# A change to a kernel

A Trainium2 kernel in raw Bass. Each change is traced through the code before it is run; then its result is given, and at the end why.

## The inputs

From the reference program:

~~~python
kernel_name = 'mk_gnn_resnorm_d4_gnn_r32_5e09a2'
~~~

The reference program's inputs, by name, type and shape:

~~~text
x: float32 [3125, 128]
src: int32 [50000]
dst: int32 [50000]
edge_attr_128: float32 [50000, 128]
L0_gnn_u: float32 [1, 64]
L0_gnn_W1a: float32 [256, 256]
L0_gnn_b1a: float32 [256]
L0_gnn_W1b: float32 [256, 256]
L0_gnn_b1b: float32 [256]
L0_gnn_W2a: float32 [384, 256]
L0_gnn_b2a: float32 [256]
L0_gnn_W2b: float32 [256, 128]
L0_gnn_b2b: float32 [128]
L1_gnn_W1: float32 [128, 128]
L1_gnn_att_src1: float32 [4, 32]
L1_gnn_att_dst1: float32 [4, 32]
L1_gnn_b1: float32 [128]
L1_gnn_W2: float32 [128, 128]
L1_gnn_att_src2: float32 [1, 128]
L1_gnn_att_dst2: float32 [1, 128]
L1_gnn_b2: float32 [128]
L2_gnn_Ws0: float32 [128, 256]
L2_gnn_Wn0: float32 [128, 256]
L2_gnn_b0: float32 [256]
L2_gnn_Ws1: float32 [256, 256]
L2_gnn_Wn1: float32 [256, 256]
L2_gnn_b1: float32 [256]
L2_gnn_Ws2: float32 [256, 128]
L2_gnn_Wn2: float32 [256, 128]
L2_gnn_b2: float32 [128]
L3_gnn_mlp_w: float32 [128, 128]
L3_gnn_mlp_b: float32 [128]
L3_gnn_scale: float32 [128]
~~~

## The kernel

This version passes the check below. Parts that the changes do not touch are left out, as marked.

~~~python
from contextlib import ExitStack
import concourse.bass as bass
from concourse import mybir
F32 = mybir.dt.float32
BF16 = mybir.dt.bfloat16
I32 = mybir.dt.int32
ALU = mybir.AluOpType
ACT = mybir.ActivationFunctionType
AX_X = mybir.AxisListType.X
P = 128
N_NODES, N_EDGES, D = 3125, 50000, 128
NB = -(-N_EDGES // P)
NT = 26
NODES = NT * P
S = NB + NT - 1
# ... lines 16 to 18 left out
CH = 98
NCH = 4
BCH = S // 4
COLS = 416
NCOL = NODES // COLS
PAD_NODE = NODES - 1
RING_GROUPS = {"mlp": 12, "sage0": 13, "sage1": 13, "sage2": 13}
RING_FIRST = {"mlp": 9, "sage0": 0, "sage1": 0, "sage2": 0}
# ... lines 27 to 29 left out
EPS = 1e-5
HEADS = 4
assert NG % UNROLL == 0 and UNROLL % 2 == 0 and S % (2 * G) == 0 and NCH * CH >= NB and NCOL * COLS == NODES and S <= 512 and NT * P > N_NODES + 1
assert all(n > LAG + 1 and NB + RING_FIRST[k] <= 16 * n * G for k, n in RING_GROUPS.items())
WEIGHTS = {"W1a": (2, 256), "W1bT": (2, 256), "W2a": (3, 256), "W2b": (2, 128), "gW1": (1, 128), "gW2": (1, 128),
# ... lines 35 to 42 stand in the diff
        out[name] = at
# ... lines 44 to 50 stand in the diff
SUMS = {"mlp": 2 * P + 1, "gat1": D + 2 * HEADS, "gat2": D + 2, "sage0": P, "sage1": 2 * P, "sage2": P, "pool": 2 * D}
# ... lines 52 to 60 stand in the diff
NPACK = -(-NT // 4)
TERMS = (384, 448)
def fills_read(upto, who):
    return sum(f[2] == who for f in FILLS[:upto])
def packs(per):
    return [list(range(a, min(a + per, NT))) for a in range(0, NT, per)]
SAGE = ["sage0", "sage1", "sage2"]
SQUARED = ["mlp", "gat1", "gat2", "sage0", "sage1", "sage2", "pool"]
SUMMED_ON_DVE = ["mlp", "gat1", "gat2", "sage1", "pool"]
def ring_counts():
    out, had = {}, [0] * max(RING_GROUPS.values())
    for k, n in RING_GROUPS.items():
        for j in range(NBG):
            had[j % n] += 16 * min(G, NB - j * G)
# ... lines 75 to 81 stand in the diff
        def sem(name):
            return ctx.enter_context(nc.semaphore(name))
        table = {k: nc.dram_tensor(f"table_{k}", (NODES, ROW[k]), F32, kind="Internal").ap() for k in PASSES}
        neg_rows = nc.dram_tensor("neg_rows", (S, P), BF16, kind="Internal").ap()
        rel_rows = nc.dram_tensor("rel_rows", (S, P), BF16, kind="Internal").ap()
        ps = ctx.enter_context(nc.psum_tensor("ps", [P, 8, 512], F32))
        big = sb("big", [P, 6, NODES])
        x_sb = sb("x_sb", [P, NT, D])
        xT = sb("xT", [P, NODES])
# ... lines 91 to 97 stand in the diff
        iota_i = sb("iota_i", [P, S], I32)
        iota = sb("iota", [P, S])
        part_i = sb("part_i", [P, 1], I32)
        part = sb("part", [P, 1])
        src_idx = sb("src_idx", [P, S], I32)
        dst_rel = sb("dst_rel", [P, S])
        last_rel = sb("last_rel", [P, S])
        tile_i = sb("tile_i", [1, S], I32)
        block_i = sb("block_i", [1, S], I32)
        slot_i = {"mlp": sb("slot_mlp", [1, S], I32), "sage": sb("slot_sage", [1, S], I32)}
        neg_one = sb("neg_one", [P, 1])
        src_block = sb("src_block", [P, NB], I32)
        zeros = sb("zeros", [1, 512])
        adst = sb("adst", [P, NT, 3 * HEADS], BF16)
        Wc = sb("Wc", [P, 2, 256])
        bc = sb("bc", [1, 256])
        gcat = {"gat1": sb("gcat1", [P, D + 2 * HEADS]), "gat2": sb("gcat2", [P, D + 2])}
        att_block = sb("att_block", [P, 2 * HEADS])
        head_mask = sb("head_mask", [P, HEADS])
        small = sb("small", [P, 8, NT * HEADS])
        stat = sb("stat", [P, 3, NT])
        inv_row = sb("inv_row", [P, NT])
# ... lines 120 to 157 left out
        sum_T = big[:, 0:3, :]
        def sum_rows(k):
            at = lo if k == "sage2" else 0
            return part_of_big(at, NT * SUMS[k]).rearrange("p (t f) -> p t f", t=NT)
        spare = big[:, 2, :]
        node_sums = ps[:, 0:7, :].rearrange("p a n -> p (a n)")[:, 0:NODES].rearrange("p (t f) -> p t f", t=NT)
        slot_f = {"mlp": ea_sb[0:1, 0, :, :].rearrange("p g e -> p (g e)")[:, 0:S], "sage": s_run[0:1, 0, 0:S]}
        over = {"mlp": ea_sb[0:1, 1, :, :].rearrange("p g e -> p (g e)")[:, 0:S], "sage": s_run[0:1, 1, 0:S]}
        big_rows = big[:, 3:5, :].rearrange("p a n -> p (a n)").rearrange("p (t f) -> p t f", t=NT)
        y_flat = y_sb[:, :, :].rearrange("p t f -> p (t f)")
        turned = y_flat[:, 0:2048].rearrange("p (b g f) -> p b g f", b=2, g=G)
        hp = y_flat[:, 2048:3072].rearrange("p (b n) -> p b n", b=2)
        hidden = h_sb[:, :, :].rearrange("p t f -> p (t f)")[:, 0:8 * COLS].rearrange("p (k u n) -> p k u n", k=2, u=4)
        flags = y_sb[0:1, :, :].rearrange("p t f -> p (t f)")
        def neg_node(m):
            return hidden[:, 0, m, :]
        def pos_node(m):
            return hidden[:, 1, m, :]
        def weight(name, c, m0=0, m=None):
# ... lines 177 to 185 stand in the diff
            return row.unsqueeze(1).to_broadcast([P, NT, D])
        def pick(t):
            return slice(t * P, (t + 1) * P)
        def pack_columns(u):
            tiles = packs(4)[u]
            return slice(tiles[0] * D, (tiles[-1] + 1) * D)
        edges_loaded, weights_loaded, x_loaded = sem("edges_loaded"), sem("weights_loaded"), sem("x_loaded")
# ... lines 193 to 203 left out
        fill_done, read_by = sem("fill_done"), {"act": sem("read_by_act"), "dve": sem("read_by_dve")}
# ... lines 205 to 215 left out
        y_half, y_made, row_summed = sem("y_half"), sem("y_made"), sem("row_summed")
        squares_summed = sem("squares_summed")
        sums_scaled = sem("sums_scaled")
        edges_weighed, loops_weighed, loops_added, attended = (
            sem("edges_weighed"), sem("loops_weighed"), sem("loops_added"), sem("attended"))
        totals_bounded, totals_inverted = sem("totals_bounded"), sem("totals_inverted")
        negative_ready, positive_ready = sem("negative_ready"), sem("positive_ready")
        agg_scaled = sem("agg_scaled")
        slots_ready, sums_read = sem("slots_ready"), sem("sums_read")
        ring_filled = [sem(f"ring_filled{q}") for q in range(max(RING_GROUPS.values()))]
# ... lines 226 to 231 stand in the diff
        edge_product, pre_ready, parts_ready, elu_ready = (
            sem("edge_product"), sem("pre_ready"), sem("parts_ready"), sem("elu_ready"))
        neg_loaded = [sem("neg_loaded0"), sem("neg_loaded1")]
        rel_loaded = [sem("rel_loaded0"), sem("rel_loaded1")]
        squares_ready, term_done, heads_turned = sem("squares_ready"), sem("term_done"), sem("heads_turned")
# ... lines 237 to 283 left out
        def _(sp):
            sp.dma_start(edges_in[0:CH, :], edges_i).then_inc(edges_loaded, 16)
            sp.dma_start(xT[:, :], xT_in).then_inc(x_loaded, 16)
            def write_parts(to, rows_sb, per, ready):
                units = packs(per)
                for i in range(TABLE_PARTS):
# ... lines 290 to 292 left out
                    sp.dma_start(to[:, tiles, :], rows_sb[:, tiles, :]).then_inc(table_written, 16)
# ... lines 294 to 345 left out
            for u, tiles in enumerate(packs(4)):
                sp.wait_ge(x_ready, 3 * NPACK + u + 1)
# ... lines 348 to 353 left out
        def _(pool):
# ... lines 355 to 357 left out
            def gather_pass(k, *freed):
                to, loaded = [rows[:, 0], rows[:, 1]], gathered
# ... lines 360 to 391 left out
        def _(pe):
# ... lines 393 to 400 left out
            def fill(name, u):
                n = FIRST_FILL[name] + u
                if n >= RING:
                    who = FILLS[n - RING][2]
                    pe.wait_ge(read_by[who], fills_read(n - RING + 1, who))
                return ps[:, n % RING, :]
            def row_products(name, per, width, terms, bias, wait_for=None):
                for u, tiles in enumerate(packs(per)):
                    bank = fill(name, u)
                    if wait_for:
                        wait_for(tiles)
                    for i, t in enumerate(tiles):
                        to = bank[:, i * width:(i + 1) * width]
                        for n, (act, w) in enumerate(terms):
                            mm = pe.matmul(to, act[:, pick(t)], w, start=(n == 0),
                                           stop=(n == len(terms) - 1 and bias is None))
                        if bias is not None:
                            mm = pe.matmul(to, ones[0:1, :], bias, start=False, stop=True)
                    mm.then_inc(fill_done, 1)
            def column_products(name, terms_of):
                for c in range(NCOL):
                    at = slice(c * COLS, (c + 1) * COLS)
                    for m in range(2):
                        bank = fill(name, 2 * c + m)
                        terms = terms_of(m)
                        for n, (w, act) in enumerate(terms):
                            mm = pe.matmul(bank[:, 0:COLS], w, act[:, at], start=(n == 0), stop=(n == len(terms) - 1))
                        mm.then_inc(fill_done, 1)
            def turn_rows(name, of, ready, before=0):
                for u, tiles in enumerate(packs(4)):
                    bank = fill(name, u)
                    pe.wait_ge(ready, before + u + 1)
# ... lines 433 to 439 stand in the diff
            pe.wait_ge(read_by["dve"], fills_read(FIRST_FILL["Wc"], "dve"))
            for n, k in enumerate((0, 1, 3)):
                for c in range(NCH):
                    mm = pe.matmul(ps[:, 2 + n, 0:S], edges_f[0:CH, k, c, :], sel[0:CH, c, :],
                                   start=(c == 0), stop=(c == NCH - 1))
                mm.then_inc(cols_moved, 1)
            for q in range(4):
                at = slice(q * BCH, (q + 1) * BCH)
                for n, k in enumerate((1, 2)):
                    for c in range(NCH):
                        pe.matmul(ps[0:BCH, 5 + q % 2, n * P:(n + 1) * P], sel[0:CH, c, at], edges_f[0:CH, k, c, :],
                                  start=(c == 0), stop=(c == NCH - 1))
                mm = pe.matmul(ps[0:BCH, 5 + q % 2, 2 * P:2 * P + 1], moved[0:NT - 1, at], ones[0:NT - 1, 0:1],
# ... lines 453 to 457 left out
            for m in range(2):
                bank = fill("Wc", m)
# ... lines 460 to 463 left out
            bank = fill("Wc", 2)
            for k in range(2):
                pe.matmul(bank[0:1, 0:256], weight("b1b", 0, k, 1), weight("W2a", 1 + k), start=(k == 0), stop=False)
            pe.wait_ge(read_by["dve"], fills_read(FIRST_FILL["Wc"] + 2, "dve"))
# ... lines 468 to 491 left out
            pe.wait_ge(read_by["dve"], fills_read(FIRST_FILL["mT"], "dve"))
# ... lines 493 to 499 left out
            for m in range(2):
                for u, tiles in enumerate(packs(4)):
                    bank = fill("mT", 7 * m + u)
# ... lines 503 to 505 left out
            for u, tiles in enumerate(packs(4)):
                bank = fill("flag", u)
# ... lines 508 to 510 left out
            pe.wait_ge(read_by["act"], fills_read(FIRST_FILL["hid0"], "act"))
# ... lines 512 to 515 left out
            def wait_for_hidden(tiles):
                pe.wait_ge(hid0_ready, 2 * -(-(tiles[-1] + 1) * P // COLS))
# ... lines 518 to 520 left out
            pe.wait_ge(read_by["act"], fills_read(FIRST_FILL["h1"], "act"))
            row_products("h1", 3, D + 2 * HEADS, [(xT, gcat["gat1"][:, :])], None)
            def softmax_pass(k):
# ... lines 524 to 528 left out
                def take(x, b):
# ... lines 530 to 534 left out
                    for j in range(G):
                        if heads:
                            mm = pe.transpose(ps[:, 2 + b, j * P:(j + 1) * P], rows[:, b, j, 0:D], ident[:, :])
                        else:
                            to = ps[:, b, j * P:(j + 1) * P]
# ... lines 540 to 616 left out
            pe.wait_ge(read_by["act"], fills_read(FIRST_FILL["gT"], "act"))
            softmax_pass("gat1")
            turn_rows("gT", lambda t: y_sb[:, t, :], g1_ready)
            pe.wait_ge(read_by["act"], fills_read(FIRST_FILL["h2"], "act"))
            row_products("h2", 3, D + 2, [(big[:, 3, :], gcat["gat2"][:, :])], None)
            pe.wait_ge(read_by["act"], fills_read(FIRST_FILL["x2T"], "act"))
# ... lines 623 to 629 left out
            def sum_pass(k):
# ... lines 631 to 633 left out
                for g in range(NG):
# ... lines 635 to 640 left out
                    def row(j, half):
                        return ring[:, bass.ds(slots_of[j], 1), half * P:(half + 1) * P].rearrange("p o f -> p (o f)")
                    for j in range(G):
                        to = node_sums[:, bass.ds(tiles[j], 1), :].rearrange("p o f -> p (o f)")
                        mm = pe.matmul(to, onehot[:, b, j, :], row(j, 0), start=False, stop=False, skip_group_check=True)
                    if k == "sage1":
                        if g:
                            pe.wait_ge(accumulated, sums_before(k) + G * g)
# ... lines 649 to 663 stand in the diff
            pe.wait_ge(agg_scaled, 2 * NPACK)
            for c in range(NCOL):
                at = slice(c * COLS, (c + 1) * COLS)
                for m in range(2):
                    bank = fill("sh1", 2 * c + m)
                    pe.matmul(bank[:, 0:COLS], weight("Ws1", 0, m * P, P), big[:, 4, at], start=True, stop=False)
                    for t in range(at.start // P, -(-at.stop // P)):
                        lo, hi = max(at.start, t * P), min(at.stop, (t + 1) * P)
                        pe.matmul(bank[:, lo - at.start:hi - at.start], (h_sb if m == 0 else y_sb)[:, t, 0:P],
                                  ident[:, lo - t * P:hi - t * P], start=False, stop=False)
                    pe.matmul(bank[:, 0:COLS], weight("Ws1", 1, m * P, P), big[:, 5, at], start=False, stop=True)\
# ... lines 675 to 686 stand in the diff
                pe.wait_ge(agg3_ready, u + 1)
                for i, t in enumerate(tiles):
                    mm = pe.transpose(bank[:, i * P:(i + 1) * P], y_sb[:, t, :], ident[:, :])
                mm.then_inc(fill_done, 1)
# ... lines 691 to 699 stand in the diff
            links = [0]
            def link(ins):
                links[0] += 1
# ... lines 703 to 709 stand in the diff
            fills = [0]
            def filled(name, u):
                n = FIRST_FILL[name] + u
                act.wait_ge(fill_done, n + 1)
                return ps[:, n % RING, :]
            def copy_rows(name, per, width, to, func=ACT.Copy):
                for u, tiles in enumerate(packs(per)):
                    bank = filled(name, u)[:, 0:len(tiles) * width].rearrange("p (t f) -> p t f", f=width)
                    act.activation(to[:, tiles[0]:tiles[-1] + 1, 0:width], bank, func).then_inc(read_by["act"], 1)
            def copy_turned(name, to):
                for u, tiles in enumerate(packs(4)):
                    bank = filled(name, u)
                    act.activation(to[:, tiles[0] * P:(tiles[-1] + 1) * P], bank[:, 0:len(tiles) * P], ACT.Copy)\
                       .then_inc(read_by["act"], 1)
            low = big[:, 0:2, :].rearrange("p a n -> p (a n)").rearrange("p (t f) -> p t f", t=NT)
            wide = big[:, 3:5, :].rearrange("p a n -> p (a n)").rearrange("p (t f) -> p t f", t=NT)
            def square_distances(k, x, b, values):
                if not early(x, 2):
                    act.wait_ge(summed, base[k] + x - 1)
                for j in range(G):
                    ins = act.activation(onehot[:, b, j, :], iota[:, 0:P], ACT.Square,
                                         bias=values[:, bass.ds(x * G + j, 1)], scale=-1.0)
                ins.then_inc(squares_ready, 1)
# ... lines 733 to 743 left out
            act.activation(mean, zeros, ACT.Copy, scale=0.0).then_inc(acc_zeroed, 1)
            def exponentials_of_hidden(g):
# ... lines 746 to 748 left out
                act.activation(halves[g % 2], pre(g % 2), ACT.Relu, scale=-1.0).then_inc(parts_ready, 1)
                act.wait_ge(parts_ready, 2 * g + 1)
                act.activation(halves[g % 2], halves[g % 2], ACT.Exp, scale=-1.0).then_inc(parts_ready, 1)
# ... lines 752 to 761 left out
            for u, tiles in enumerate(packs(4)):
                act.activation(flags[:, tiles[0] * P:(tiles[-1] + 1) * P],
                               filled("flag", u)[0:1, 0:len(tiles) * P], ACT.Copy).then_inc(read_by["act"], 1)
            low_bias = small[:, 0, 0:2]
            link(act.mul(low_bias, weight("b2a", 0), -1.0))
            def low_exp(u):
                act.wait_ge(hid0_parts, 2 * u + 1)
                act.activation(neg_node(u % 4), neg_node(u % 4), ACT.Exp, scale=-1.0).then_inc(hid0_parts, 1)
            for c in range(NCOL):
                for m in range(2):
                    u = 2 * c + m
                    bank = filled("hid0", u)
                    if u >= 4:
                        act.wait_ge(hid0_ready, u - 3)
                    act.activation(neg_node(u % 4), bank[:, 0:COLS], ACT.Relu, bias=low_bias[:, m:m + 1],
                                   scale=-1.0).then_inc(hid0_parts, 1)
# ... lines 778 to 780 left out
            def norm(n):
                for u in range(NPACK):
                    act.wait_ge(centered, (n - 1) * NPACK + u + 1)
                    at = pack_columns(u)
                    act.activation(spare[:, at], y_flat[:, at], ACT.Square).then_inc(squared, 1)
                act.wait_ge(var_ready, n)
                act.activation(stat[:, 1, :], stat[:, 2, :], ACT.Sqrt).then_inc(rooted, 1)
# ... lines 788 to 790 left out
            def softmax_pass(k):
# ... lines 792 to 811 left out
                def exponentials(x, b):
# ... lines 813 to 815 left out
                    act.activation(gaps[:, b, 0, :], rise[:, b, :], ACT.Relu).then_inc(gaps_split, 1)
                    act.activation(gaps[:, b, 1, :], rise[:, b, :], ACT.Relu, scale=-1.0).then_inc(gaps_split, 1)
                    act.wait_ge(gaps_split, 2 * (at + x + 1))
                    act.activation(gaps[:, b], gaps[:, b], ACT.Exp, scale=-1.0).then_inc(exp_ready, 1)
# ... lines 820 to 836 left out
            for step in range(NPACK + 1):
                if step < NPACK:
                    at = pack_columns(step)
                    act.wait_ge(attended, step + 1)
                    act.activation(spare[:, at], y_flat[:, at], ACT.Relu, scale=-1.0).then_inc(negative_ready, 1)
                if step:
                    at = pack_columns(step - 1)
                    act.wait_ge(negative_ready, step)
                    act.activation(spare[:, at], spare[:, at], ACT.Exp, scale=-1.0).then_inc(g_low, 1)
            copy_turned("gT", big[:, 3, :])
            copy_rows("h2", 3, D + 2, h_sb)
            softmax_pass("gat2")
            norm(2)
            copy_turned("x2T", xT)
            def relu_columns(name, bias, to):
                for c in range(NCOL):
                    for m in range(2):
                        bank = filled(name, 2 * c + m)
                        act.activation(big[:, to + m, c * COLS:(c + 1) * COLS], bank[:, 0:COLS], ACT.Relu,
                                       bias=weight(bias, 0)[:, m:m + 1]).then_inc(read_by["act"], 1)
            def mark_pass(k):
                for g in range(NG):
                    square_distances(k, g, g % 2, dst_rel)
# ... lines 860 to 866 stand in the diff
            copy_rows("p2", 4, D, h_sb)
            mark_pass("sage2")
            norm(3)
            softmax_pass("pool")
# ... lines 871 to 878 stand in the diff
            links = [0]
            def link(ins):
                links[0] += 1
                ins.then_inc(dve_link, 1)
# ... lines 883 to 885 left out
            link(dve.memset(ones[:, :], 1.0))
# ... lines 887 to 892 left out
            link(dve.tensor_scalar(ends[:, :], iota[:, 0:NT], float(P), float(P), ALU.mult, ALU.add))
            for c in range(NCH):
                dve.tensor_scalar(chunk_part[:, c:c + 1], part[:, :], float(c * CH), None, ALU.add)
                ins = dve.tensor_scalar(below[0:CH, c, :], ends[0:CH, :], edges_f[0:CH, 1, c, P - 1:P], None, ALU.is_gt)
            ins.then_inc(below_ready, 1)
# ... lines 898 to 902 left out
            dve.tensor_copy(tile_i[:, :], ps[0:1, 1, 0:S])
            dve.tensor_scalar(tile_f[:, :], ps[:, 1, 0:S], float(P), None, ALU.mult)
            link(dve.tensor_tensor(block_f[:, :], iota[:, :], ps[:, 1, 0:S], ALU.subtract))
            dve.tensor_copy(block_i[:, :], block_f[0:1, :])
            for c in range(NCH):
                ins = dve.tensor_scalar(sel[0:CH, c, :], block_f[0:CH, :], chunk_part[0:CH, c:c + 1], None, ALU.is_equal)
            ins.then_inc(sel_ready, 1)
            def find_slots(k):
                n = RING_GROUPS[{"mlp": "mlp", "sage": "sage0"}[k]] * G
# ... lines 912 to 914 left out
                for m in (8, 4, 2, 1):
                    link(dve.tensor_scalar(over[k], slot_f[k], float(m * n), float(-m * n), ALU.is_ge, ALU.mult))
                    link(dve.tensor_tensor(slot_f[k], slot_f[k], over[k], ALU.add))
                dve.tensor_copy(slot_i[k][:, :], slot_f[k]).then_inc(slots_ready, 1)
            def filled(name, u):
# ... lines 920 to 926 stand in the diff
                                  spread("b1a").unsqueeze(1).to_broadcast([P, len(tiles), 256]), ALU.add)\
                   .then_inc(read_by["dve"], 1)
            dve.wait_ge(cols_moved, 1)
            dve.tensor_copy(src_idx[:, 0:S], ps[:, 2, 0:S]).then_inc(src_ready, 1)
            dve.wait_ge(cols_moved, 3)
            dve.tensor_tensor(dst_rel[:, :], ps[:, 3, 0:S], tile_f[:, :], ALU.subtract)
            link(dve.tensor_copy(moved_last, ps[:, 4, 0:S]))
            link(dve.tensor_tensor(last_f[:, :], ps[:, 3, 0:S], moved_last, ALU.not_equal))
            link(dve.scalar_tensor_tensor(last_rel[:, :], dst_rel[:, :], 1.0, last_f[:, :], ALU.add, ALU.mult))
            link(dve.tensor_scalar(last_rel[:, :], last_rel[:, :], -1.0, None, ALU.add))
            dve.drain().then_inc(tables_ready, 1)
            for q in range(4):
                dve.wait_ge(rows_moved, q + 1)
                bank = ps[0:BCH, 5 + q % 2, :]
                link(dve.tensor_scalar(tile_col[0:BCH, q:q + 1], bank[:, 2 * P:2 * P + 1], float(P), None, ALU.mult))
                link(dve.tensor_copy(row_f[0:BCH, q, 0, :], bank[:, P:2 * P]))
                link(dve.tensor_tensor(row_f[0:BCH, q, 0, :], bank[:, 0:P], row_f[0:BCH, q, 0, :], ALU.not_equal))
                dve.tensor_scalar(row_b[0:BCH, q, 0, :], row_f[0:BCH, q, 0, :], NEG, None, ALU.mult)
                ins = dve.tensor_scalar(row_b[0:BCH, q, 1, :], bank[:, 0:P], tile_col[0:BCH, q:q + 1], None,
                                        ALU.subtract)
                ins.then_inc(rows_ready_parts, 1)
# ... lines 948 to 950 left out
            for i in range(2):
                dve.tensor_scalar(att_block[:, i * HEADS:(i + 1) * HEADS], head_mask[:, :],
                                  weight("att1", 0, i, 1), None, ALU.mult).then_inc(terms_built, 1)
            dve.wait_ge(terms_built, 2)
            dve.sem_inc(att_built, 1)
            for m in range(2):
                dve.tensor_copy(Wc[:, m, :], filled("Wc", m)[:, 0:256]).then_inc(read_by["dve"], 1)
            dve.tensor_copy(bc[:, :], filled("Wc", 2)[0:1, 0:256]).then_inc(read_by["dve"], 1)
            dve.tensor_copy(gcat["gat1"][:, D:D + 2 * HEADS], filled("att", 0)[:, 0:2 * HEADS])\
               .then_inc(read_by["dve"], 1)
            dve.tensor_copy(gcat["gat2"][:, D:D + 2], filled("att", 1)[:, 0:2]).then_inc(read_by["dve"], 1)
# ... lines 962 to 966 left out
            def adding(k, g, tiles, bank_of, acc):
                def add(j):
                    to = acc(tiles[j])
# ... lines 970 to 972 left out
                    dve.tensor_tensor(to, to, bank_of(j), ALU.add).then_inc(accumulated, 1)
# ... lines 974 to 982 left out
            def add_node_terms(g):
# ... lines 984 to 987 left out
                for j in range(G):
                    ins = dve.tensor_tensor(pre(g % 2)[:, j:j + 1, :], pre(g % 2)[:, j:j + 1, :],
                                            ring_of("mlp")[:, bass.ds(slots_of[j], 1), :], ALU.add)
                ins.then_inc(pre_ready, 1)
# ... lines 992 to 1017 left out
            dve.sem_inc(mean_ready, 1)
            dve.wait_ge(x_rows_loaded, 16)
            for c in range(NCOL):
# ... lines 1021 to 1025 left out
                for m in range(2):
                    u = 2 * c + m
                    dve.wait_ge(hid0_parts, 2 * (u + 1))
                    dve.wait_ge(read_by["act"], fills_read(FIRST_FILL["hid0"] + u + 1, "act"))
# ... lines 1030 to 1034 left out
            def of_pack(u):
                return slice(packs(4)[u][0], packs(4)[u][-1] + 1)
            def bank_rows(name, u):
                return filled(name, u)[:, 0:len(packs(4)[u]) * D].rearrange("p (t f) -> p t f", f=D)
            def pause(u):
# ... lines 1040 to 1045 left out
            def norm(n, *makers):
                first = (n - 1) * NPACK
                def sum_rows_of(u):
                    dve.wait_ge(y_made, first + u + 1)
                    dve.tensor_reduce(stat[:, 0, of_pack(u)], y_sb[:, of_pack(u), :], AX_X, ALU.add)\
                       .then_inc(row_summed, 1)
                def center(u):
                    dve.wait_ge(row_summed, first + u + 1)
                    dve.scalar_tensor_tensor(y_sb[:, of_pack(u), :], per_node(stat[:, 0, of_pack(u)]), 1.0 / D,
                                             y_sb[:, of_pack(u), :], ALU.mult, ALU.subtract).then_inc(centered, 1)
                def sum_squares(u):
                    dve.wait_ge(squared, first + u + 1)
                    dve.tensor_reduce(stat[:, 2, of_pack(u)], spare.rearrange("p (t f) -> p t f", t=NT)[:, of_pack(u), :],
                                      AX_X, ALU.add).then_inc(squares_summed, 1)
                in_packs(*makers, sum_rows_of, center, pause, sum_squares)
                dve.wait_ge(squares_summed, first + NPACK)
                dve.tensor_scalar(stat[:, 2, :], stat[:, 2, :], 1.0 / D, EPS, ALU.mult, ALU.add).then_inc(var_ready, 1)
                dve.wait_ge(rooted, n)
                link(dve.reciprocal(stat[:, 0, :], stat[:, 1, :]))
                for u in range(NPACK):
                    dve.scalar_tensor_tensor(x_sb[:, of_pack(u), :], y_sb[:, of_pack(u), :], -1.0,
                                             per_node(stat[:, 0, of_pack(u)]), ALU.mult, ALU.mult).then_inc(x_ready, 1)
                dve.wait_ge(x_ready, first + NPACK)
# ... lines 1069 to 1072 left out
            def wait_for_join(u):
                dve.wait_ge(read_by["dve"], fills_read(FIRST_FILL["out0"] + u + 1, "dve"))
                dve.sem_inc(y_made, 1)
            norm(1, join_mlp, wait_for_join)
            def split_terms(k):
# ... lines 1078 to 1086 left out
                dve.sem_inc(adst_ready, 1)
            def softmax_pass(k):
# ... lines 1089 to 1102 left out
                def weigh(x, b):
# ... lines 1104 to 1107 left out
                    dve.tensor_tensor(hp[:, b, :], value, gaps[:, b, 1, :], ALU.mult).then_inc(hp_ready, 1)
# ... lines 1109 to 1113 left out
                def run_products(x, b):
                    dve.wait_ge(hp_ready, at + x + 1)
                    dve.tensor_tensor_scan(w_run[:, b, :], gaps[:, b, 0, :], hp[:, b, :], w_run[:, 1 - b, G * P - 1:G * P],
                                           ALU.mult, ALU.add).then_inc(run_ready, 1)
# ... lines 1118 to 1194 left out
            def attention_output(k, acc, bias):
# ... lines 1196 to 1233 left out
                def add_bias(u):
                    dve.wait_ge(loops_added, first + u + 1)
                    row = spread(bias).unsqueeze(1).to_broadcast([P, len(packs(4)[u]), D])
# ... lines 1237 to 1239 left out
            dve.wait_ge(read_by["act"], fills_read(FIRST_FILL["gT"], "act"))
# ... lines 1241 to 1245 left out
            def join_elu(u):
                dve.wait_ge(positive_ready, u + 1)
                dve.scalar_tensor_tensor(y_sb[:, of_pack(u), :],
                                         spare.rearrange("p (t f) -> p t f", t=NT)[:, of_pack(u), :], -1.0,
                                         y_sb[:, of_pack(u), :], ALU.add, ALU.add).then_inc(g1_ready, 1)
            in_packs(*attention_output("gat1", softmax_pass("gat1"), "gb1"), pause, pause, positive_side, join_elu)
            dve.wait_ge(read_by["act"], fills_read(FIRST_FILL["x2T"], "act"))
            split_terms("gat2")
            def join_attention(u):
                dve.wait_ge(attended, NPACK + u + 1)
                dve.tensor_tensor(y_sb[:, of_pack(u), :], y_sb[:, of_pack(u), :], x_sb[:, of_pack(u), :], ALU.add)\
                   .then_inc(y_made, 1)
            norm(2, *attention_output("gat2", softmax_pass("gat2"), "gb2"), join_attention)
# ... lines 1259 to 1265 left out
            def add_wide(g):
                tiles = step_values(mybir.EngineType.DVE, tile_i, g, NT - 1)
                dve.wait_ge(summed, base["sage1"] + g + 1)
                accumulate("sage1", g, tiles, lambda j: ps[:, 7, j * P:(j + 1) * P].unsqueeze(1),
                           lambda t: y_sb[:, bass.ds(t, 1), :])
            def scaled_sums(u, to):
# ... lines 1272 to 1282 stand in the diff
            for u in range(NPACK):
                link(scaled_sums(u, h_sb))
                dve.tensor_tensor(y_sb[:, of_pack(u), :], y_sb[:, of_pack(u), :], per_node(inv_row[:, of_pack(u)]),
                                  ALU.mult).then_inc(agg_scaled, 1)
# ... lines 1287 to 1303 stand in the diff
            acc = softmax_pass("pool")
            def totals(u):
                return acc[:, of_pack(u), D:2 * D]
            def bound_totals(u):
                dve.tensor_scalar(totals(u), totals(u), 1.0, None, ALU.max).then_inc(totals_bounded, 1)
            def invert_totals(u):
                dve.wait_ge(totals_bounded, u + 1)
                dve.reciprocal(totals(u), totals(u)).then_inc(totals_inverted, 1)
            def divide(u):
# ... lines 1313 to 1328 stand in the diff
    n = NCH * CH * P
    src = np.zeros(n, np.int32)
    src[:N_EDGES] = a["src"]
    src_blocks = np.ascontiguousarray(src[:NB * P].reshape(NB, P).T)
    dst = np.full(n + 2, PAD_NODE, np.int32)
# ... lines 1334 to 1337 left out
    edges_i = np.ascontiguousarray(np.stack(tables).reshape(4, NCH, CH, P).transpose(2, 0, 1, 3)).reshape(CH, -1)
    ea = np.zeros((NB * P, D), np.float32)
    ea[:N_EDGES] = a["edge_attr_128"]
    ea_blocks = np.ascontiguousarray(ea.reshape(NB, P, D).transpose(0, 2, 1))
    x_rows = np.zeros((NODES, D), np.float32)
    x_rows[:N_NODES] = a["x"]
    def head_last(w, axis):
        shape = list(w.shape)
        if w.shape == (HEADS, D // HEADS):
            return w.T
        cut_shape = shape[:axis] + [HEADS, D // HEADS] + shape[axis + 1:]
        return np.swapaxes(w.reshape(cut_shape), axis, axis + 1).reshape(shape)
    gW1, gW2 = head_last(a["L1_gnn_W1"], 1), head_last(a["L1_gnn_W2"], 0)
    weights = {"W1a": a["L0_gnn_W1a"], "W1bT": a["L0_gnn_W1b"].T, "W2a": a["L0_gnn_W2a"], "W2b": a["L0_gnn_W2b"],
               "gW1": gW1, "gW2": gW2, "gW1T": gW1.T, "gW2T": gW2.T, "b1b": a["L0_gnn_b1b"].reshape(2, P).T,
               "att1": np.stack([head_last(a["L1_gnn_att_src1"], 0).reshape(P),
                                 head_last(a["L1_gnn_att_dst1"], 0).reshape(P)], axis=1),
               "att2": np.stack([a["L1_gnn_att_src2"].reshape(P), a["L1_gnn_att_dst2"].reshape(P)], axis=1),
 "Ws0": a["L2_gnn_Ws0"], "Wn0": a["L2_gnn_Wn0"],
               "Ws1": a["L2_gnn_Ws1"], "Wn1": a["L2_gnn_Wn1"], "Ws2": a["L2_gnn_Ws2"], "Wn2": a["L2_gnn_Wn2"],
               "mlpT": a["L3_gnn_mlp_w"].T, "b2a": a["L0_gnn_b2a"].reshape(2, P).T,
               "sb0": a["L2_gnn_b0"].reshape(2, P).T, "sb1": a["L2_gnn_b1"].reshape(2, P).T}
# ... lines 1360 to 1372 stand in the diff
    import concourse.bacc as _bacc
    from concourse import mybir as _mybir
    from concourse.bass_utils import run_bass_kernel_spmd as _run
    nc = _bacc.Bacc("TRN2", target_bir_lowering=False, num_devices=1)
# ... lines 1377 to 1381 left out
    program(nc, *args)
    r = _run(nc, [arrays], core_ids=[0])
    return r.results[0]["out_0"]
~~~

## The check

Each version is built for the chip and then run in the instruction-level simulator with its race detector on. The run must end, and the outputs must be finite and agree with the reference within bounds. A version can fail by a data race, a semaphore race, a deadlock, NaN or inf, wrong values, a read of memory that it has not written, or a refusal by the build. The simulator fills memory that was never written with NaN and refuses most reads of bytes that still belong to an earlier tile.

## Change 1, to the kernel above

~~~diff
--- before.py
+++ after.py
@@ -35,8 +35,7 @@
            "gW1T": (1, 128), "gW2T": (1, 128), "att1": (1, 2), "att2": (1, 2), "b1b": (1, 2),
            "Ws0": (1, 256), "Wn0": (1, 256), "Ws1": (2, 256), "Wn1": (2, 256), "Ws2": (2, 128), "Wn2": (2, 128),
            "mlpT": (1, 128), "b2a": (1, 2), "sb0": (1, 2), "sb1": (1, 2)}
-BIAS_ROWS = {"sb2": 128, "mlp_b": 128}
-SPREAD_ROWS = {"b1a": 256, "b2b": 128, "gb1": 128, "gb2": 128, "scale": 128}
+SPREAD_ROWS = {"sb2": 128, "mlp_b": 128, "b1a": 256, "b2b": 128, "gb1": 128, "gb2": 128, "scale": 128}
 def offsets(sizes):
     at, out = 0, {}
     for name, n in sizes.items():
@@ -44,7 +43,6 @@
         at += n
     return out, at
 W_AT, W_COLS = offsets({k: c * n for k, (c, n) in WEIGHTS.items()})
-B_AT, B_COLS = offsets(BIAS_ROWS)
 R_AT, R_COLS = offsets(SPREAD_ROWS)
 PASSES = ["mlp", "gat1", "gat2", "sage0", "sage1", "sage2", "pool"]
 ROW = {"mlp": 256, "gat1": D + HEADS, "gat2": D + 1, "sage0": 128, "sage1": 256, "sage2": 128, "pool": 128}
@@ -52,9 +50,9 @@
 SOFTMAX = {"gat1": (0, HEADS), "gat2": (1, 1), "pool": (2, 0)}
 STAGES = [("tab0", 13, "dve"), ("Wc", 3, "dve"), ("att", 2, "dve"), ("mT", 14, "act"), ("flag", 7, "act"),
           ("hid0", 16, "act"), ("out0", 7, "dve"), ("x1T", 7, "act"), ("h1", 9, "act"),
-          ("gT", 7, "act"), ("h2", 9, "act"), ("x2T", 7, "act"), ("aT", 7, "act"), ("sh0", 16, "act"), ("p1", 13, "act"),
-          ("sh1", 16, "act"), ("p2", 7, "act"), ("out2", 7, "dve"), ("last", 14, "act")]
-FILLS = [(name, u, who) for name, n, who in STAGES for u in range(n)]
+          ("gT", 7, "act"), ("h2", 9, "act"), ("x2T", 7, "act"), ("aT", 7, "act"), ("sh0", 16, "dve"), ("p1", 13, "act"),
+          ("sh1", 16, "act"), ("p2", 7, "act"), ("last", 14, "act dve")]
+FILLS = [(name, u, who.split()[u % len(who.split())]) for name, n, who in STAGES for u in range(n)]
 FIRST_FILL = {name: [f[0] for f in FILLS].index(name) for name, _, _ in STAGES}
 RING = 4
 TABLE_PARTS = 4
@@ -75,7 +73,7 @@
             out[k, j] = had[j % n]
     return out
 RING_COUNT = ring_counts()
-def program(nc, edges_i, src_blocks, ea_blocks, x_rows, xT_in, wpack, bpack, rpack, out):
+def program(nc, edges_i, src_blocks, ea_blocks, x_rows, xT_in, wpack, rpack, out):
     with ExitStack() as ctx:
         def sb(name, shape, dt=F32):
             return ctx.enter_context(nc.sbuf_tensor(name, shape, dt))
@@ -91,7 +89,6 @@
         h_sb = sb("h_sb", [P, NT, D + 2 * HEADS])
         y_sb = sb("y_sb", [P, NT, D])
         w_sb = sb("w_sb", [P, W_COLS])
-        b_sb = sb("b_sb", [1, B_COLS])
         r_sb = sb("r_sb", [P, R_COLS])
         ident = sb("ident", [P, P])
         ones = sb("ones", [P, P])
@@ -177,9 +174,6 @@
             n = WEIGHTS[name][1]
             at = W_AT[name] + c * n + m0
             return w_sb[:, at:at + (n - m0 if m is None else m)]
-        def bias_row(name, m0=0, m=None):
-            at = B_AT[name] + m0
-            return b_sb[0:1, at:at + (BIAS_ROWS[name] - m0 if m is None else m)]
         def spread(name):
             return r_sb[:, R_AT[name]:R_AT[name] + SPREAD_ROWS[name]]
         def over_tiles(row):
@@ -226,6 +220,8 @@
         src_loaded = sem("src_loaded")
         agg3_ready = sem("agg3_ready")
         out_written = sem("out_written")
+        self_done, self_read, self_added, hidden_ready = (
+            sem("self_done"), sem("self_read"), sem("self_added"), sem("hidden_ready"))
         gathered = [sem("gathered0"), sem("gathered1")]
         onehot_ready, summed, accumulated = sem("onehot_ready"), sem("summed"), sem("accumulated")
         ea_loaded = [sem("ea_loaded0"), sem("ea_loaded1")]
@@ -433,7 +429,7 @@
                     for i, t in enumerate(tiles):
                         mm = pe.transpose(bank[:, i * P:(i + 1) * P], of(t), ident[:, :])
                     mm.then_inc(fill_done, 1)
-            pe.wait_ge(weights_loaded, 48)
+            pe.wait_ge(weights_loaded, 32)
             pe.wait_ge(x_loaded, 16)
             pe.wait_ge(sel_ready, 1)
             row_products("tab0", 2, 256, [(xT, weight("W1a", 0))], None)
@@ -649,15 +645,31 @@
                         for j in range(G):
                             mm = pe.matmul(ps[:, 7, j * P:(j + 1) * P], onehot[:, b, j, :], row(j, 1), start=True, stop=True)
                     mm.then_inc(summed, 1)
+                    if k == "sage0" and g % 6 == 5 and g // 6 < 2 * NCOL:
+                        column_self_term(g // 6)
+                    if k == "sage2" and g % 12 == 11 and g // 12 < NPACK:
+                        row_self_term(g // 12)
+            def column_self_term(u):
+                if u:
+                    pe.wait_ge(self_read, u)
+                c, m = divmod(u, 2)
+                pe.matmul(ps[:, 7, 0:COLS], weight("Ws0", 0, m * P, P), xT[:, c * COLS:(c + 1) * COLS],
+                          start=True, stop=True).then_inc(self_done, 1)
+            def row_self_term(u):
+                pe.wait_ge(self_read, 2 * NCOL + u)
+                for i, t in enumerate(packs(4)[u]):
+                    to = ps[:, 7, i * D:(i + 1) * D]
+                    pe.matmul(to, big[:, 0, pick(t)], weight("Ws2", 0), start=True, stop=False)
+                    mm = pe.matmul(to, big[:, 1, pick(t)], weight("Ws2", 1), start=False, stop=True)
+                mm.then_inc(self_done, 1)
             pe.wait_ge(slots_ready, 2)
             pe.wait_ge(read_by["act"], fills_read(FIRST_FILL["aT"], "act"))
             sum_pass("sage0")
             pe.wait_ge(sums_read, NPACK)
             turn_rows("aT", lambda t: y_sb[:, t, :], agg_scaled)
             pe.wait_ge(read_by["act"], fills_read(FIRST_FILL["sh0"], "act"))
-            column_products("sh0", lambda m: [(weight("Ws0", 0, m * P, P), xT),
-                                              (weight("Wn0", 0, m * P, P), sum_T[:, 0, :])])
-            pe.wait_ge(read_by["act"], fills_read(FIRST_FILL["p1"], "act"))
+            column_products("sh0", lambda m: [(weight("Wn0", 0, m * P, P), sum_T[:, 0, :])])
+            pe.wait_ge(hidden_ready, 2 * NCOL)
             row_products("p1", 2, 256, [(big[:, 4, :], weight("Wn1", 0)), (big[:, 5, :], weight("Wn1", 1))], None)
             pe.wait_ge(read_by["act"], fills_read(FIRST_FILL["sh1"], "act"))
             sum_pass("sage1")
@@ -675,12 +687,9 @@
                       .then_inc(fill_done, 1)
             pe.wait_ge(read_by["act"], fills_read(FIRST_FILL["p2"], "act"))
             row_products("p2", 4, D, [(big[:, 0, :], weight("Wn2", 0)), (big[:, 1, :], weight("Wn2", 1))], None)
-            pe.wait_ge(read_by["act"], fills_read(FIRST_FILL["out2"], "act"))
+            pe.wait_ge(read_by["act"], fills_read(FIRST_FILL["last"], "act"))
             sum_pass("sage2")
             pe.wait_ge(sums_read, 3 * NPACK)
-            row_products("out2", 4, D, [(big[:, 0, :], weight("Ws2", 0)), (big[:, 1, :], weight("Ws2", 1))],
-                         bias_row("sb2"))
-            pe.wait_ge(read_by["dve"], fills_read(FIRST_FILL["last"], "dve"))
             softmax_pass("pool")
             for u, tiles in enumerate(packs(4)):
                 bank = fill("last", 2 * u)
@@ -691,9 +700,7 @@
                 bank = fill("last", 2 * u + 1)
                 pe.wait_ge(read_by["act"], fills_read(FIRST_FILL["last"] + 2 * u + 1, "act"))
                 for i, t in enumerate(tiles):
-                    to = bank[:, i * D:(i + 1) * D]
-                    pe.matmul(to, xT[:, pick(t)], weight("mlpT", 0), start=True, stop=False)
-                    mm = pe.matmul(to, ones[0:1, :], bias_row("mlp_b"), start=False, stop=True)
+                    mm = pe.matmul(bank[:, i * D:(i + 1) * D], xT[:, pick(t)], weight("mlpT", 0), start=True, stop=True)
                 mm.then_inc(fill_done, 1)
         @block.scalar
         def _(act):
@@ -703,7 +710,6 @@
                 ins.then_inc(act_link, 1)
                 act.wait_ge(act_link, links[0])
             act.dma_start(w_sb[:, :], wpack).then_inc(weights_loaded, 16)
-            act.dma_start(b_sb[:, :], bpack).then_inc(weights_loaded, 16)
             act.dma_start(r_sb[:, :], rpack.rearrange("o n -> (o n)").partition_broadcast(P)).then_inc(weights_loaded, 16)
             act.dma_start(src_block[:, :], src_blocks).then_inc(src_loaded, 16)
             act.dma_start(x_sb[:, :, :], x_rows.rearrange("(t p) f -> p t f", p=P)).then_inc(x_rows_loaded, 16)
@@ -860,7 +866,11 @@
                     mark_edges(k, g, g % 2)
             mark_pass("sage0")
             copy_turned("aT", big[:, 0, :])
-            relu_columns("sh0", "sb0", 4)
+            for c in range(NCOL):
+                for m in range(2):
+                    at = big[:, 4 + m, c * COLS:(c + 1) * COLS]
+                    act.wait_ge(self_added, 2 * c + m + 1)
+                    act.activation(at, at, ACT.Relu).then_inc(hidden_ready, 1)
             copy_rows("p1", 2, 256, low)
             mark_pass("sage1")
             relu_columns("sh1", "sb1", 0)
@@ -871,8 +881,6 @@
             for u, tiles in enumerate(packs(4)):
                 at = pack_columns(u)
                 act.activation(xT[:, at], filled("last", 2 * u)[:, 0:len(tiles) * P], ACT.Copy).then_inc(read_by["act"], 1)
-                act.activation(y_flat[:, at], filled("last", 2 * u + 1)[:, 0:len(tiles) * D], ACT.Relu)\
-                   .then_inc(read_by["act"], 1)
             norm(4)
         @block.vector
         def _(dve):
@@ -920,7 +928,7 @@
                 n = FIRST_FILL[name] + u
                 dve.wait_ge(fill_done, n + 1)
                 return ps[:, n % RING, :]
-            dve.wait_ge(weights_loaded, 48)
+            dve.wait_ge(weights_loaded, 32)
             for u, tiles in enumerate(packs(2)):
                 dve.tensor_tensor(big_rows[:, tiles[0]:tiles[-1] + 1, :],
                                   filled("tab0", u).rearrange("p (t f) -> p t f", t=2)[:, 0:len(tiles), :],
@@ -1272,11 +1280,22 @@
                 return dve.tensor_tensor(to[:, of_pack(u), 0:D], node_sums[:, of_pack(u), :],
                                          per_node(inv_row[:, of_pack(u)]), ALU.mult)
             dve.sem_inc(acc_zeroed, 1)
+            for u in range(2 * NCOL):
+                c, m = divmod(u, 2)
+                dve.wait_ge(self_done, u + 1)
+                dve.tensor_scalar(big[:, 4 + m, c * COLS:(c + 1) * COLS], ps[:, 7, 0:COLS],
+                                  weight("sb0", 0)[:, m:m + 1], None, ALU.add).then_inc(self_read, 1)
             sum_pass("sage0")
             for u in range(NPACK):
                 scaled_sums(u, y_sb).then_inc(agg_scaled, 1)
             dve.wait_ge(agg_scaled, NPACK)
             dve.sem_inc(sums_read, NPACK)
+            dve.wait_ge(self_read, 2 * NCOL)
+            for u in range(2 * NCOL):
+                c, m = divmod(u, 2)
+                at = big[:, 4 + m, c * COLS:(c + 1) * COLS]
+                dve.tensor_tensor(at, filled("sh0", u)[:, 0:COLS], at, ALU.add).then_inc(self_added, 1)
+                dve.sem_inc(read_by["dve"], 1)
             dve.wait_ge(read_by["act"], fills_read(FIRST_FILL["sh0"], "act"))
             zero("sage1", y_sb[:, :, :])
             sum_pass("sage1")
@@ -1287,17 +1306,21 @@
             dve.wait_ge(agg_scaled, 2 * NPACK)
             dve.sem_inc(sums_read, NPACK)
             dve.sem_inc(acc_zeroed, 1)
-            dve.wait_ge(read_by["act"], fills_read(FIRST_FILL["out2"], "act"))
+            dve.wait_ge(read_by["act"], fills_read(FIRST_FILL["last"], "act"))
+            for u, tiles in enumerate(packs(4)):
+                dve.wait_ge(self_done, 2 * NCOL + u + 1)
+                row = spread("sb2").unsqueeze(1).to_broadcast([P, len(tiles), D])
+                bank = ps[:, 7, 0:len(tiles) * D].rearrange("p (t f) -> p t f", f=D)
+                dve.tensor_tensor(y_sb[:, of_pack(u), :], bank, row, ALU.add).then_inc(self_read, 1)
+            dve.wait_ge(self_read, 2 * NCOL + NPACK)
             sum_pass("sage2")
-            for u in range(NPACK):
-                scaled_sums(u, y_sb).then_inc(sums_scaled, 1)
-            dve.wait_ge(sums_scaled, NPACK)
-            dve.sem_inc(sums_read, NPACK)
             def join_sage(u):
-                dve.tensor_tensor(y_sb[:, of_pack(u), :], bank_rows("out2", u), y_sb[:, of_pack(u), :], ALU.add)\
-                   .then_inc(read_by["dve"], 1)
+                for t in packs(4)[u]:
+                    ins = dve.scalar_tensor_tensor(y_sb[:, t, :], node_sums[:, t, :], inv_row[:, t:t + 1], y_sb[:, t, :],
+                                                   ALU.mult, ALU.add)
+                ins.then_inc(sums_read, 1)
             def add_residual(u):
-                dve.wait_ge(read_by["dve"], fills_read(FIRST_FILL["out2"] + u + 1, "dve"))
+                dve.wait_ge(sums_read, 2 * NPACK + u + 1)
                 dve.scalar_tensor_tensor(y_sb[:, of_pack(u), :], y_sb[:, of_pack(u), :], 0.0, x_sb[:, of_pack(u), :],
                                          ALU.max, ALU.add).then_inc(y_made, 1)
             norm(3, join_sage, add_residual)
@@ -1313,16 +1336,21 @@
                 dve.wait_ge(totals_inverted, u + 1)
                 dve.tensor_tensor(y_sb[:, of_pack(u), :], acc[:, of_pack(u), 0:D], totals(u), ALU.mult)\
                    .then_inc(agg3_ready, 1)
+            def add_mlp_bias(u):
+                bank = filled("last", 2 * u + 1)[:, 0:len(packs(4)[u]) * D].rearrange("p (t f) -> p t f", f=D)
+                row = spread("mlp_b").unsqueeze(1).to_broadcast([P, len(packs(4)[u]), D])
+                dve.tensor_tensor(y_sb[:, of_pack(u), :], bank, row, ALU.add).then_inc(read_by["dve"], 1)
             def scale_output(u):
-                dve.wait_ge(read_by["act"], fills_read(FIRST_FILL["last"] + 2 * u + 2, "act"))
+                dve.wait_ge(read_by["dve"], fills_read(FIRST_FILL["last"] + 2 * u + 2, "dve"))
                 row = spread("scale").unsqueeze(1).to_broadcast([P, len(packs(4)[u]), D])
-                dve.tensor_tensor(y_sb[:, of_pack(u), :], y_sb[:, of_pack(u), :], row, ALU.mult).then_inc(y_half, 1)
+                dve.scalar_tensor_tensor(y_sb[:, of_pack(u), :], y_sb[:, of_pack(u), :], 0.0, row, ALU.max, ALU.mult)\
+                   .then_inc(y_half, 1)
             def add_both_residuals(u):
                 dve.wait_ge(y_half, u + 1)
                 dve.scalar_tensor_tensor(y_sb[:, of_pack(u), :], x_sb[:, of_pack(u), :], 2.0, y_sb[:, of_pack(u), :],
                                          ALU.mult, ALU.add).then_inc(y_made, 1)
             dve.wait_ge(table_written, 16 * 7 * TABLE_PARTS)
-            norm(4, bound_totals, invert_totals, divide, pause, scale_output, add_both_residuals)
+            norm(4, bound_totals, invert_totals, divide, pause, add_mlp_bias, scale_output, add_both_residuals)
 def lay_out(inputs):
     import numpy as np
     a = {k: np.asarray(v) for k, v in inputs.items()}
@@ -1360,13 +1388,11 @@
     cols = []
     for name, (c, m) in WEIGHTS.items():
         cols.append(weights[name].reshape(c, P, m).transpose(1, 0, 2).reshape(P, c * m))
-    bias = {"sb2": a["L2_gnn_b2"],
-            "mlp_b": a["L3_gnn_mlp_b"]}
-    spread = {"b1a": a["L0_gnn_b1a"], "b2b": a["L0_gnn_b2b"], "gb1": head_last(a["L1_gnn_b1"], 0), "gb2": a["L1_gnn_b2"], "scale": a["L3_gnn_scale"]}
+    spread = {"sb2": a["L2_gnn_b2"], "mlp_b": a["L3_gnn_mlp_b"],
+              "b1a": a["L0_gnn_b1a"], "b2b": a["L0_gnn_b2b"], "gb1": head_last(a["L1_gnn_b1"], 0), "gb2": a["L1_gnn_b2"], "scale": a["L3_gnn_scale"]}
     return {
         "edges_i": edges_i, "src_blocks": src_blocks, "ea_blocks": ea_blocks, "x_rows": x_rows, "xT_in": np.ascontiguousarray(x_rows.T),
         "wpack": np.ascontiguousarray(np.concatenate(cols, axis=1)),
-        "bpack": np.concatenate([bias[k].reshape(-1) for k in BIAS_ROWS]).reshape(1, -1),
         "rpack": np.concatenate([spread[k].reshape(-1) for k in SPREAD_ROWS]).reshape(1, -1),
     }
 def kernel(**inputs):
~~~

### Trace

1. The diff, hunk by hunk.
 - Rows: `BIAS_ROWS`, `bpack`, `b_sb` go; `sb2` and `mlp_b` move to `SPREAD_ROWS`.
 - `STAGES`: `sh0` is read by DVE, `out2` is gone, `last` alternates "act dve".
 - New semaphores `self_done`, `self_read`, `self_added`, `hidden_ready`.
 - `weights_loaded` waits go from 48 to 32.
 - PE: self terms into bank 7 inside sage0 and sage2; `sh0` has one term; waits before `p1`, `sage2` and `pool` change.
 - ACT: in-place Relu on `big[:, 4 + m]`; the `last` odd Relu is gone.
 - DVE: reads bank 7 into `big[:, 4:6]` and `y_sb`; adds `sh0`; new `join_sage`, `add_mlp_bias`, `scale_output`.
 - Host: packing of `rpack`.

2. Loads. Two DMAs remain on `weights_loaded`, 16 each, so 32 means both landed in full. `rpack` is concatenated by iterating `SPREAD_ROWS`, the same order `offsets` uses, and the spread dict has all seven names. The `args` line is left out. Closed as far as printed.

3. Fill indices. tab0 0, Wc 13, att 16, mT 18, flag 32, hid0 39, out0 55, x1T 62, h1 69, gT 78, h2 85, x2T 94, aT 101, sh0 108, p1 124, sh1 137, p2 153, last 160 to 173. DVE reads before index 108: 13+3+2+7 = 25. For `last`, even u is act and odd u is dve by `who.split()[u % 2]`.

4. Bank 7 in sage0. `node_sums` covers 3328 fp32, banks 0 to 6 (6.5 banks). S = 391+25 = 416. `turned` and the 512-wide banks fit G = 4, so NG = 104. `g % 6 == 5 and g // 6 < 16` fires at g = 5, 11, ..., 95: 16 units. First: no wait, 416 columns from bank start, `self_done` 1. Middle u = 8: waits `self_read` 8. Last u = 15: waits 15. DVE waits `self_done` u+1, then increments `self_read` on the instruction itself. Does a `start=True` there disturb the running sums? The Trainium skill's PSUM page limits the clear to the bank written, here bank 7. No.

5. Could DVE's loop, placed before its `sum_pass("sage0")`, starve PE? sage0 is not in `SUMMED_ON_DVE`, its one-hots come from ACT's `mark_pass`, and `acc_zeroed` is incremented before the loop. No printed line makes PE need later DVE work. Whether `big[:, 4:6]` also holds sage0's gathered ring cannot be decided; those lines are left out.

6. Bank 7 in sage2. `g % 12 == 11` with quotient below 7 fires at g = 11 to 83, seven units. u = 0 waits `self_read` 16, met by sage0; u = 1 waits 17, after DVE's first pack. DVE waits 17 to 23 on `self_done`. `big[:, 0]` and `big[:, 1]` come from ACT's `relu_columns("sh1", "sb1", 0)`, awaited before `p2`. `y_sb` was last read by PE in `sh1`; the DVE wait on all act fills up to `last` includes `p2`, issued and filled after `sh1`. Closed.

7. The `sh0` addition. The new DVE lines are:
 `dve.tensor_tensor(at, filled("sh0", u)[:, 0:COLS], at, ALU.add).then_inc(self_added, 1)`
 `dve.sem_inc(read_by["dve"], 1)`
 Trip u = 0: waits `fill_done` 109, reads bank 108 % 4 = 0, and increments `self_added` on completion. The second line is a separate increment with no wait between. Trip 4 reads bank 0 again; trip 15 reads index 123, bank 3.

8. Who relies on `read_by["dve"]`? PE's `fill("sh0", 4)` has n = 112, and `FILLS[108][2]` is dve, so it waits for `fills_read(109, "dve")` = 26, then writes bank 0 with `start=True`. Does value 26 mean that trip 0 has finished reading bank 0? The value before was 25, and the 26th increment is the standalone one. The Trainium skill's PSUM page says that sequencer-only instructions, semaphore operations among them, wait only for earlier instructions to be dispatched, and that the increment must sit on the producing engine instruction, or on a drain. So 26 may be reached while the 416-column read is in flight.

9. Is there another order? `self_added` goes only to ACT: `act.wait_ge(self_added, 2 * c + m + 1)`, then Relu and `hidden_ready`. PE waits for `hidden_ready` 16 only after all sixteen `sh0` fills. `fill_done` orders PE before DVE, not the reverse. DVE's next trip waits on `fill_done` 110, which fills 0 to 3 may already have met. Nothing orders trip 0's read before matmul 112's write, and the same holds for fills 113 to 123. The neighbouring standalone increments follow a completion wait: `dve.wait_ge(agg_scaled, NPACK)` before `sums_read`, `dve.wait_ge(terms_built, 2)` before `att_built`. This one lacks it. The suspicion stands: same PSUM bank, a DVE read against a TensorE write, unordered.

10. Does `p1` suffer too? n = 124 writes bank 0 after `hidden_ready` 16, which implies all sixteen additions and Relus complete. That closes both banks and `big[:, 4:6]`.

11. Relu in place: DVE's bias write to `at` is covered by `dve.wait_ge(self_read, 2 * NCOL)`, and ACT's read by `self_added`. Closed.

12. `join_sage`: one PSUM input, one SBUF input, and pointer scalar `inv_row[:, t:t + 1]`, all legal. `sums_read` stands at 14 after sage1 and rises to 21. `add_residual(u)` waits 15+u; PE waits 21 before `pool`. The increment sits on the last tile of a pack in DVE's FIFO. Closed.

13. `last`. PE's odd fill u = 2 is n = 165 and needs `add_mlp_bias(0)`; that waits only for fill 161, which needs `divide(0)`. No cycle. `scale_output(u)` waits for `fills_read(162 + 2u, "dve")`, one more per pack, with the increment on the bias instruction. Relu after bias is kept by `ALU.max` with 0.0 before the scale. Closed.

14. Weighing. Arithmetic and counts agree, and no cycle or illegal operand appears. The one fault found is the detached `dve.sem_inc(read_by["dve"], 1)`, which releases a `sh0` bank before its reader is known to be done. The missing order is in the program itself and first met at fill 112. The forecast is a data race on PSUM bank 0 between DVE's addition and PE's next `sh0` matmul. What remains open is the left-out ring placement.

Verdict before the run: it fails with a data race (chance of passing: 10 in 100).

### Result

The version failed with a data race.

~~~text
PsumBankConflict: PSUM bank conflict (core 0): PE WRITE(ps) and the earlier DVE READ(ps) both use PSUM bank 0, partitions 0-31, and nothing orders them: the earlier instruction is DVE instruction #4399 and engine PE is only synchronized with DVE instructions through #4398.
Prior Instruction I-58764 : DVE TensorTensor wait:S[fill_done]>=109 out=[dt.float32@big_set+13312:[[19968, 128], [1, 416]]] in=[dt.float32@ps_set:[[4096, 128], [1, 416]], dt.float32@big_set+13312:[[19968, 128], [1, 416]]] op=AluOpType.add  update:S[self_added]++1
Current Instruction I-21983 :  PE Matmult wait:S[read_by_dve]>=26 out=[dt.float32@ps_set:[[4096, 128], [1, 416]]] in=[dt.float32@big_set+832:[[19968, 128], [1, 416]], dt.float32@w_sb_set+2822:[[4748, 128], [1, 128]]] start_tensor_calc=True stop_tensor_calc=True tile_size=(128, 128) tile_position=(0, 0)  update:S[fill_done]++1
~~~

## Trying a fix

Steps 7 to 9 found this fault: DVE #4399 is trip 0's bank 0 addition, and PE's `read_by_dve>=26` is met by the detached `sem_inc`. A wait on `self_added` must precede it, as in `wait_for_join`. No other printed release has the slip.

~~~diff
--- before.py
+++ after.py
@@ -1296,4 +1296,5 @@
                 at = big[:, 4 + m, c * COLS:(c + 1) * COLS]
                 dve.tensor_tensor(at, filled("sh0", u)[:, 0:COLS], at, ALU.add).then_inc(self_added, 1)
+                dve.wait_ge(self_added, u + 1)
                 dve.sem_inc(read_by["dve"], 1)
             dve.wait_ge(read_by["act"], fills_read(FIRST_FILL["sh0"], "act"))
~~~

Trip u now waits for its own addition, so value 26 + u of `read_by_dve` follows the bank read, and later fills of that bank are ordered behind it. `self_added` has only this producer and, once trip u's addition has met its `fill_done` wait, reaches u + 1 without further help from ACT or PE, so no cycle and no changed count arises. The risk left is a second fault hidden behind this one, in sage2's early write of `y_sb` or in `last`, where left-out lines decide. Chance of passing: 84 in 100.

The patched version passed the check.

The run confirms that the detached release was the fault the check met; the patched version was not run on a chip. The patch cures it, giving up DVE's freedom to issue the next addition before the last completes. "must precede it" holds only while the bare `sem_inc` stays and no drain carries the increment. The addition could instead carry `.then_inc(read_by["dve"], 1)` in place of `self_added`, with ACT's wait moved to the matching counts of `read_by["dve"]`. "No other printed release has the slip" guesses at left-out lines before `mean_ready`, `adst_ready` and the `acc_zeroed` increment ahead of sage0.

## Why change 1 failed

The rule is in the Trainium skill's PSUM page: a sequencer-only increment waits for dispatch, not completion. Before the change, `relu_columns` released each `sh0` bank on the activation that read it.

A chip would be exposed too: the same page says a TensorE write meeting a VectorE read in one bank and quadrant raises `PSUM_COLLISION` and can return wrong data. How often the two would overlap is not run.

The trace in hindsight. The deciding steps are 7 to 9, and they hold.

Steps 4 and 5 took some support from lines not printed; step 5 left open where sage0's ring lies relative to `big[:, 4:6]`. The patched version keeps those bias writes and passes, which settles that doubt for the checker only. Its pass also agrees with the closings in steps 6 and 10 to 13. The trace named no second fault, and the run showed none.

To carry over. When an engine's read of a PSUM bank or another buffer gets a new completion semaphore, check that the semaphore releasing the buffer to another engine is still incremented by the reading instruction itself or a later compute instruction of its engine, by a drain behind it, or after a wait on its completion, and not by a bare `sem_inc` behind it.
